# A change to a kernel

A Trainium2 kernel in raw Bass for eight cores. Each change is traced through the code before it is run; then its result is given, and at the end why.

## The inputs

From the reference program:

~~~python
kernel_name = 'mk_recurrent_d1_jaxref_1024_4e6351'
~~~

The reference program's inputs, by name, type and shape, before any split over the cores:

~~~text
L0_attn_x: float32 [2, 8192, 1024]
L0_attn_Wq: float32 [1024, 1024]
L0_attn_bq: float32 [1024]
L0_attn_Wk: float32 [1024, 1024]
L0_attn_bk: float32 [1024]
L0_attn_Wv: float32 [1024, 1024]
L0_attn_bv: float32 [1024]
L0_attn_Wo: float32 [1024, 1024]
L0_attn_bo: float32 [1024]
L0_ffn_W_fc: float32 [4096, 1024]
L0_ffn_ln_w: float32 [4096]
L0_ffn_ln_b: float32 [4096]
L0_ffn_W_proj: float32 [1024, 4096]
~~~

## The kernel

This version passes the check below. Parts that the changes do not touch are left out, as marked.

~~~python
import numpy as np
from contextlib import ExitStack
import ml_dtypes
import concourse.bass as bass
import concourse.mybir as mybir
F32 = mybir.dt.float32
BF16 = mybir.dt.bfloat16
AF = mybir.ActivationFunctionType
ALU = mybir.AluOpType
AXX = mybir.AxisListType.X
D = 1024
HP = 8
FF = 4096
HCN = FF // 128
SEQ = 8192
NG = SEQ // 512
OWN = SEQ // 4
LN_EPS = 1e-5
ABS_EPS = 1e-6
def build():
    nc = bass.Bass("TRN2", target_bir_lowering=False)
    def inp(name, shape, dt=F32):
        return nc.dram_tensor(name, shape, dt, kind="ExternalInput").ap()
# ... lines 24 to 40 left out
    y = nc.dram_tensor("y", [OWN, D], F32, kind="ExternalOutput").ap()
    K_dram = nc.dram_tensor("K_dram", [HP, 128, SEQ], BF16).ap()
    V_dram = nc.dram_tensor("V_dram", [HP, 128, 64 * 192], BF16).ap()
    xn_dram = nc.dram_tensor("xn_dram", [4, 128, 4096], BF16).ap()
    z_dram = nc.dram_tensor("z_dram", [HCN, 128, OWN], F32).ap()
    wp_dram = nc.dram_tensor("wp_dram", [HCN, 128, D], BF16).ap()
    es = ExitStack()
    def sb(name, shape, dt=F32):
        return es.enter_context(nc.sbuf_tensor(name, shape, dt))
    S = nc.alloc_semaphore
    identb = sb("identb", [128, 128], BF16)
    ones_f = sb("ones_f", [128, 128])
# ... lines 53 to 67 left out
    psS = [es.enter_context(nc.psum_tensor(f"psS{i}", [128, 1024], F32)) for i in range(2)]
    pb = [es.enter_context(nc.psum_tensor(f"pb{i}", [128, 512], F32)) for i in range(4)]
    esA = ExitStack()
    sbA = lambda name, shape, dt=F32: esA.enter_context(nc.sbuf_tensor(name, shape, dt))
# ... lines 72 to 94 left out
    acc1 = esW.enter_context(nc.sbuf_tensor("acc1", [128, D], F32))
    acc0 = esW.enter_context(nc.sbuf_tensor("acc0", [128, D], F32))
    zb = [esW.enter_context(nc.sbuf_tensor(f"zb{i}", [128, D], F32)) for i in range(3)]
    wo_sb = esW.enter_context(nc.sbuf_tensor("wo_sb", [128, 8 * D], BF16))
    esB = ExitStack()
    sbB = lambda name, shape, dt=F32: esB.enter_context(nc.sbuf_tensor(name, shape, dt))
    xn5 = sbB("xn5", [128, 4 * 4096], BF16)
    wfc = [sbB(f"wfc{i}", [128, D], BF16) for i in range(3)]
    zst = [sbB(f"zst{i}", [128, 512]) for i in range(4)]
    wfb = [sbB(f"wfb{i}", [128, D]) for i in range(2)]
    ta = sbB("ta", [128, D], BF16)
    tb = sbB("tb", [128, D], BF16)
    wpo = [sbB(f"wpo{i}", [128, D], BF16) for i in range(2)]
    free = sbB("free", [128, D], BF16)
    Ksb = sbB("Ksb", [128, SEQ], BF16)
    Vsb = sbB("Vsb", [128, 64 * 192], BF16)
    Pb = [sbB(f"Pb{i}", [128, 1024], BF16) for i in range(5)]
    rs = [sbB(f"rs{i}", [128, 512]) for i in range(2)]
    cx = [sbB(f"cx{i}", [128, 512]) for i in range(2)]
    ey = [sbB(f"ey{i}", [128, 512]) for i in range(2)]
    esB.close()
    esD = ExitStack()
    sbD = lambda name, shape, dt=F32: esD.enter_context(nc.sbuf_tensor(name, shape, dt))
    wpp = sbD("wpp", [128, HCN * D], BF16)
    hT = [sbD(f"hT{i}", [128, HCN * 256], BF16) for i in range(2)]
    t1 = [sbD(f"t1{i}", [128, 512]) for i in range(2)]
    hsq = [sbD(f"hsq{i}", [128, D], BF16) for i in range(2)]
# ... lines 122 to 126 left out
    meanc = sbD("meanc", [128, 16])
    negmu = sbD("negmu", [128, 16])
    varc = sbD("varc", [128, 16])
    rstdc = sbD("rstdc", [128, 16])
# ... lines 131 to 168 left out
    q_kv = [S(f"q_kv{i}") for i in range(4)]
    s_S = S("scores")
    s_ex = S("exps")
    s_mask = S("masked")
    s_r1 = S("pv_first_rounds")
    s_pv = S("pv")
    s_ue = S("unit_copied")
    s_sh = S("unit_halves_shifted")
    s_nr = S("unit_norm_steps")
    q_wf = [S("q_wf0"), S("q_wf1")]
    s_tn = S("ternary_steps")
    s_tern = S("ternary_done")
    q_wp = [S("q_wp0"), S("q_wp1")]
    q_xt = S("q_xt")
    s_fl = S("fc_low_half_done")
    s_f = S("fc_done")
    s_zc = S("fc_copied")
    q_z = [S(f"q_z{i}") for i in range(4)]
    q_w2 = S("q_w2")
    q_wo = S("q_wo")
    q_bo = S("q_bo")
    q_zb = [S(f"q_zb{i}") for i in range(3)]
    s_gelu = S("gelu_done")
    s_hsq = S("h_squared")
    s_ha = S("h_added")
    s_hqa = S("h2_summed")
    s_hr = S("h_sums_folded")
    s_cp = S("c_rows_pe")
    s_cc = S("c_rows_copied")
    s_st = S("h_stats_pe")
    s_sd = S("h_stats_dve")
    s_sa = S("h_stats_act")
    q_f = [S("q_f0"), S("q_f1")]
    s_pj = S("proj_done")
    s_t = S("t_steps")
    s_si = S("silu_done")
    s_wo = S("wo_done")
    s_o = S("out_steps")
    q_y = [S("q_y0"), S("q_y1")]
    KU = lambda g, p: 4 * g + 4 * (g // 4) + p
    QU = lambda s, p: 20 * s + 16 + p
    NU = 80
    NST = [16 * s + 10 for s in range(4)]
    UNITS = [(q, s) for q in range(8) for s in range(4)]
    G0 = [0]
    for q, s in UNITS:
        G0.append(G0[-1] + NST[s])
    NSTEP = G0[-1]
    def parts_of(s):
        d = 16 * s
        return ([[(kc, 0, 0)] for kc in range(d + 4)] +
                [[(d + 4 + i, 1, 0), (d + 12 + i, 3, 384)] for i in range(4)] +
                [[(d + 8 + i, 2, 0), (d + 9 + i, 2, 256)] for i in (0, 2)])
    STEPS = [(u, q, s, parts) for u, (q, s) in enumerate(UNITS) for parts in parts_of(s)]
    DIAG = [parts[0][0] >= 16 * s for (u, q, s, parts) in STEPS]
    NDIAG = [0]
    for d in DIAG:
        NDIAG.append(NDIAG[-1] + d)
    AV1 = [[] for _ in range(NSTEP + 4)]
    AV2 = [[] for _ in range(NSTEP + 4)]
    for G in range(NSTEP):
        u, k = STEPS[G][0], G - G0[STEPS[G][0]]
        at = G + 2 if u == 0 else max(G + 2, G0[u] + 4 + k // 2)
        AV1[at].append(G)
        AV2[at + 1].append(G)
    NB = 4 * HCN
    FILL0 = 64
    FILL = [0]
    hold = FILL0
    for G in range(NSTEP):
        k, n = G - G0[STEPS[G][0]], FILL[-1]
        if G < hold or k < 2 or 4 <= k < 7 or len(STEPS[G][3]) == 2:
            more = 0
        elif k < 4:
            more = 2 * k - 2
        else:
            more = 2
        more = min(more, 8 - n % 8, 8 * (NB + 1) - n)
        FILL.append(n + more)
        if more and (n + more) % 8 == 0:
            hold = G + 2
    assert FILL[-1] == 8 * (NB + 1)
    FDONE = [next(G for G in range(NSTEP) if FILL[G + 1] >= 8 * n + 16) for n in range(NB)]
    BLOCKS_AT = {G: [n for n in range(NB) if FDONE[n] == G] for G in set(FDONE)}
    NORM = {}
    at = 0
    for u in range(31):
        at = max(at, G0[u + 1] + 2)
        for i in range(14):
            NORM[at] = (u, i)
            at += 1
    PREP, ORDER = {}, []
    nf, np_, todo = 0, 0, []
    for G in range(NSTEP):
        if DIAG[G] or G in NORM:
            continue
        if not todo:
            if nf < HCN and nf <= np_ + 1 and (nf < 3 or G > FDONE[4 * (nf - 3) + 3] + 1):
                ORDER.append(nf)
                nf += 1
            elif np_ < HCN and np_ < nf:
                ORDER.append(HCN + np_)
                np_ += 1
            else:
                continue
            todo = [(len(ORDER) - 1, i) for i in range(3 if ORDER[-1] < HCN else 6)]
        PREP[G] = todo.pop(0)
    assert len(ORDER) == 64 and not todo
    TILE_AT = [ORDER.index(j) for j in range(64)]
    FREE_AT = {G0[4 * q + 3] + min(16 * r + 15, NST[3] - 1): (q + 1, r) for q in range(7) for r in range(4)}
    tr_ps = [psS[0][:, 0:512].bitcast(BF16), psS[0][:, 512:1024].bitcast(BF16)]
    kA, kB = psS[1][:, 0:512], psS[1][:, 512:1024]
    v0, v1 = pb[0], pb[1]
    ku, qu = pb[2], pb[3]
    cA, cB = pb[0], pb[1]
    fps = [pb[2], pb[3]]
    cps = [psS[0][:, 0:512], psS[0][:, 512:1024]]
    stp, sqp = pb[0], pb[1][:, 0:512]
    wop = [psS[1][:, 0:512], psS[1][:, 512:1024]]
    def proj_over(e):
        e.wait_ge(s_ind, NU)
        e.wait_ge(s_vev, 8 * NG)
        e.wait_ge(s_xo, NG)
        e.wait_ge(s_gabs, 64)
        e.wait_ge(s_uk, 2 * NG)
        e.wait_ge(s_bd, 4)
        e.wait_ge(s_gd, 3)
        e.wait_ge(q_ko[0], 16 * 32)
        e.wait_ge(q_ko[1], 16 * 32)
        e.wait_ge(q_vo[0], 16 * 8)
        e.wait_ge(q_vo[1], 16 * 8)
        e.wait_ge(q_xn, 16 * 4)
    def attn_over(e):
        e.wait_ge(s_pv, NSTEP)
        e.wait_ge(s_nr, 12 * 32)
    def ffn1_over(e):
        e.wait_ge(s_f, 4 * HCN)
        e.wait_ge(s_zc, 4 * HCN)
        for i in range(4):
            e.wait_ge(q_z[i], 16 * HCN)
    def prep_over(e):
        e.wait_ge(s_tern, 64)
        e.wait_ge(q_wp[0], 16 * 16)
        e.wait_ge(q_wp[1], 16 * 16)
    def sync_program(e):
        def load_x(g, sub):
            if g:
                e.wait_ge(s_xn, 4 * (g - 1) + sub + 1)
            r0 = 512 * g + 128 * sub
            e.dma_start(out=xt[:, sub * D:(sub + 1) * D], in_=x_kv[r0:r0 + 128, :]).then_inc(q_x[sub], 16)
        def load_tab(t):
            s, r = divmod(t, 5)
            if t >= 2:
                e.wait_ge(s_rope, 4 * (t - 1))
            src = tabq[s] if r == 4 else tabk[4 * s + r]
            e.dma_start(out=tab[t % 2][:], in_=src).then_inc(q_tab[t % 2], 16)
        def store_k(g, p):
            n = 4 * g + p
            e.wait_ge(s_rope, KU(g, p) + 1)
            e.dma_start(out=K_dram.rearrange("(r f) p c -> f p r c", f=4)[p][:, :, g * 512:(g + 1) * 512],
                        in_=kr[n % 2][:].rearrange("p (r c) -> p r c", r=2)).then_inc(q_ko[n % 2], 16)
# ... lines 330 to 362 left out
        def load_kv(q, r):
            e.dma_start(out=Ksb[:, 2048 * r:2048 * (r + 1)],
                        in_=K_dram[q, :, 2048 * r:2048 * (r + 1)]).then_inc(q_kv[r], 16)
            e.dma_start(out=Vsb[:, 16 * 192 * r:16 * 192 * (r + 1)],
                        in_=V_dram[q, :, 16 * 192 * r:16 * 192 * (r + 1)]).then_inc(q_kv[r], 16)
# ... lines 368 to 371 left out
        for G in range(NSTEP):
            for n in BLOCKS_AT.get(G, []):
                hc, tt = divmod(n, 4)
                e.wait_ge(s_zc, n + 1)
                e.dma_start(out=z_dram[hc, :, tt * 512:(tt + 1) * 512], in_=zst[n % 4][:]).then_inc(q_z[n % 4], 16)
            if G in FREE_AT:
                e.wait_ge(s_pv, G + 1)
# ... lines 379 to 381 left out
        for i in range(8):
            e.dma_start(out=wpp[:].rearrange("p (c n) -> p c n", c=HCN)[:, 4 * i:4 * i + 4, :],
                        in_=wp_dram.rearrange("c p n -> p c n")[:, 4 * i:4 * i + 4, :]).then_inc(q_w2, 16)
        def load_xf(tc):
            if tc >= 2:
                e.wait_ge(s_o, 8 * (tc - 1))
            e.dma_start(out=xf[tc % 2][:], in_=x_kv[tc * 512:tc * 512 + 128, :]).then_inc(q_f[tc % 2], 16)
# ... lines 389 to 399 left out
    def gpsimd_program(e):
# ... lines 401 to 413 left out
        e.dma_start(out=wsv(Wq_sb), in_=wv(Wq_p)).then_inc(q_wq, 16)
        e.memset(ones_f[:], 1.0)
        e.memset(ones_b[:], 1.0)
        for i in range(2):
            ms = e.memset(Vst[i][:].rearrange("p (c v) -> p c v", v=192)[:, :, 64:128], 1.0)
        ms.then_inc(s_const, 1)
        def load_g(j):
            if j >= 2:
                e.wait_ge(s_gabs, j - 1)
            src = WfT[j] if j < 32 else WpT[j - 32]
            e.dma_start(out=gt[j % 2][:], in_=src).then_inc(q_g[j % 2], 16)
        for g in range(NG):
            s, k = divmod(g, 4)
            e.wait_ge(s_xev, 4 * g + 1)
            if k == 0 and s >= 2:
                e.wait_ge(s_k, QU(s - 2, 3) + 1)
                e.wait_ge(q_xn, 16 * (s - 1))
            e.tensor_copy(out=xo[s % 2][:].rearrange("p (f t) -> p f t", f=8)[:, :, 128 * k:128 * (k + 1)],
                          in_=xnT[g % 2][:].rearrange("p (f t) -> p f t", f=8)[:, :, 0:128]).then_inc(s_xo, 1)
            if k == 3:
                e.wait_ge(s_xo, 4 * (s + 1))
                e.dma_start(out=xn_dram[s], in_=xo[s % 2][:]).then_inc(q_xn, 16)
            for j in range(4 * g, 4 * g + 4):
                load_g(j)
        proj_over(e)
        def load_w(n):
            j = ORDER[n]
            src = WfT[j] if j < HCN else WpT[j - HCN]
            e.dma_start(out=wfb[n % 2][:], in_=src).then_inc(q_wf[n % 2], 16)
        e.memset(acc1[:], 0.0)
        e.memset(acc0[:], 0.0).then_inc(s_const, 1)
        load_w(0)
        load_w(1)
        for n in range(64):
            e.wait_ge(s_tern, n + 1)
            if n + 2 < 64:
                load_w(n + 2)
            hc = ORDER[n] - HCN
            if hc >= 0:
                e.dma_start(out=wp_dram[hc], in_=wpo[hc % 2][:]).then_inc(q_wp[hc % 2], 16)
        e.dma_start(out=wo_sb[:].rearrange("p (c n) -> p c n", c=8),
                    in_=Wo.rearrange("(c p) n -> p c n", p=128)).then_inc(q_wo, 16)
        ffn1_over(e)
        ffn1_over(e)
        def load_z(k):
            b, i = divmod(k, 8)
            if k >= 3:
                e.wait_ge(s_gelu, k - 2)
            e.dma_start(out=zb[k % 3][:].rearrange("p (c t) -> p c t", c=4),
                        in_=z_dram.rearrange("c p t -> p c t")[:, 4 * i:4 * i + 4, 256 * b:256 * (b + 1)]
                        ).then_inc(q_zb[k % 3], 16)
# ... lines 465 to 468 left out
    def tensor_program(e):
        e.wait_ge(s_const, 2)
        def transpose_x(g, sub):
            w = 4 * g + sub
            e.wait_ge(s_xn, w + 1)
            if w >= 2:
                e.wait_ge(s_xev, w - 1)
            for fc in range(8):
                tr = e.transpose(tr_ps[w % 2][:, fc * 128:(fc + 1) * 128], xnb[w % 2][:, fc * 128:(fc + 1) * 128],
                                 identb[:])
            tr.then_inc(s_tr, 1)
        def project_k(g, p):
# ... lines 481 to 485 left out
            if u:
                e.wait_ge(s_kev, 2 * (u - 1) if p == 0 and g % 4 == 0 else 2 * u)
            for ab, bank in ((0, kA), (1, kB)):
                for fc in range(8):
                    c = fc * D + 256 * p + 128 * ab
                    mm = e.matmul(bank, Wk_sb[:, c:c + 128], xnT[g % 2][:, fc * 512:(fc + 1) * 512],
                                  start=(fc == 0), stop=(fc == 7))
            mm.then_inc(s_k, 1)
        def project_q(s, p):
            u = QU(s, p)
# ... lines 496 to 504 left out
            for ab in range(2):
                for fc in range(8):
                    c = fc * D + 256 * p + 128 * ab
                    mm = e.matmul(banks[ab], Wq_sb[:, c:c + 128], xo[s % 2][:, fc * 512:(fc + 1) * 512],
                                  start=(fc == 0), stop=(fc == 7))
            mm.then_inc(s_k, 1)
        def project_v(g, sub):
            v = 4 * g + sub
# ... lines 513 to 518 left out
            for fc in range(8):
                for half, bank in ((0, v0), (1, v1)):
                    mm = e.matmul(bank[:], xnT[g % 2][:, fc * 512 + sub * 128:fc * 512 + (sub + 1) * 128],
                                  Wv_sb[:, fc * D + 512 * half:fc * D + 512 * (half + 1)],
                                  start=(fc == 0), stop=(fc == 7))
            mm.then_inc(s_v, 1)
        def norms(u, p, bank):
            e.wait_ge(s_sq, u + 1)
            e.matmul(bank[:], ind_s[:, 128 * p:128 * (p + 1)], sq[u % 2][:, 0:512], start=(p == 0), stop=False)
            e.matmul(bank[:], ind_s[:, 512 + 128 * p:512 + 128 * (p + 1)], sq[u % 2][:, 512:1024],
                     start=False, stop=(p == 3)).then_inc(s_ind, 1)
# ... lines 530 to 570 left out
        e.wait_ge(s_bd, 2)
        e.matmul(pb[2][:, 0:16], ones_f[0:16, :], udiag[:], start=True, stop=True).then_inc(s_bp, 1)
        e.wait_ge(s_gd, 1)
        e.matmul(pb[3][:, 0:2], ones_f[:], gs2[:], start=True, stop=True).then_inc(s_gp, 1)
        proj_over(e)
        def scores(G):
            u, q, s, parts = STEPS[G]
            if G >= 2:
                e.wait_ge(s_ex, G - 1)
            if parts[0][0] == 16 * s:
                e.wait_ge(q_kv[s], 32 * (q + 1))
            b = psS[G % 2]
            qc = q * OWN + s * 512
            for kc, a, o in parts:
                w = 512 - 128 * a
                e.matmul(b[:, o:o + w], Ksb[0:64, 128 * kc:128 * (kc + 1)], Q_sb[0:64, qc + 128 * a:qc + 512],
                         start=True, stop=True)
                mm = e.matmul(b[:, 512 + o:512 + o + w], Ksb[64:128, 128 * kc:128 * (kc + 1)],
                              Q_sb[64:128, qc + 128 * a:qc + 512], start=True, stop=True, tile_position=(64, 0))
            mm.then_inc(s_S, 1)
        def weigh(H, kind, second):
            u, q, s, parts = STEPS[H]
            if not second:
# ... lines 594 to 597 left out
                if H == G0[u] and u:
                    e.wait_ge(s_ue, u)
            P = Pb[H % 5]
            first = H == G0[u] and not second
            for n, (kc, a, o) in enumerate(parts):
# ... lines 603 to 607 left out
                if kind == 0:
                    e.matmul(oA, wA[0:64], pA[0:64], start=first, stop=last)
                    mm = e.matmul(oB, wB[64:128], pB[64:128], start=first, stop=last, tile_position=(64, 0))
                else:
                    e.matmul(oB, wB[0:64], pB[0:64], start=first, stop=last)
                    mm = e.matmul(oA, wA[64:128], pA[64:128], start=first, stop=last, tile_position=(64, 0))
            mm.then_inc(s_pv if second else s_r1, 1)
        def ffn_low(n, fc):
            hc, tt = divmod(n, 4)
            if fc == 0:
                if hc == 0:
                    e.wait_ge(q_xt, 16 * 4)
                if tt == 0:
                    e.wait_ge(s_tern, TILE_AT[hc] + 1)
                if n >= 2:
                    e.wait_ge(s_zc, n - 1)
            mm = e.matmul(fps[n % 2][:], wfc[hc % 3][0:64, fc * 128:(fc + 1) * 128],
                          xn5[0:64, tt * 4096 + fc * 512:tt * 4096 + (fc + 1) * 512], start=(fc == 0), stop=False)
            if fc == 7:
                mm.then_inc(s_fl, 1)
        def ffn_high(n, fc):
            hc, tt = divmod(n, 4)
            if fc == 0:
                e.wait_ge(s_fl, n + 1)
            mm = e.matmul(fps[n % 2][:], wfc[hc % 3][64:128, fc * 128:(fc + 1) * 128],
                          xn5[64:128, tt * 4096 + fc * 512:tt * 4096 + (fc + 1) * 512], start=False, stop=(fc == 7),
                          tile_position=(64, 0))
            if fc == 7:
                mm.then_inc(s_f, 1)
        def ffn_slot(k):
            m, fc = divmod(k, 8)
            if m < NB:
                ffn_low(m, fc)
            if m:
                ffn_high(m - 1, fc)
        for G in range(NSTEP + 4):
            if G < NSTEP:
                scores(G)
            if AV1[G] + AV2[G] and AV1[G - 1]:
                e.wait_ge(s_r1, AV1[G - 1][-1] + 1)
            elif AV1[G] + AV2[G] and AV2[G - 1]:
                e.wait_ge(s_pv, AV2[G - 1][-1] + 1)
            for H in AV2[G]:
                weigh(H, G % 2, True)
            for H in AV1[G]:
                weigh(H, G % 2, False)
            if G < NSTEP:
                for k in range(FILL[G], FILL[G + 1]):
                    ffn_slot(k)
        e.wait_ge(s_ex, NSTEP)
        prep_over(e)
        for i, a in enumerate((acc1, acc1, acc0, acc0)):
            if i >= 2:
                e.wait_ge(s_cc, i - 1)
            e.matmul(cps[i % 2], ones_f[:], a[:, 512 * (i % 2):512 * (i % 2) + 512],
                     start=True, stop=True).then_inc(s_cp, 1)
        def out_proj(k):
            tc, half = divmod(k, 2)
            if k == 0:
                e.wait_ge(q_wo, 16)
            if k % 8 == 0:
                e.wait_ge(s_nr, 12 * (28 + tc // 4 + 1))
            if k >= 2:
                e.wait_ge(s_o, 4 * (k - 2) + 2)
            for cc in range(8):
                mm = e.matmul(wop[half], Q_sb[:, cc * OWN + tc * 128:cc * OWN + (tc + 1) * 128],
                              wo_sb[:, cc * D + half * 512:cc * D + (half + 1) * 512],
                              start=(cc == 0), stop=(cc == 7))
            mm.then_inc(s_wo, 1)
        def ffn_out(k):
            tc, half = divmod(k, 2)
            b = tc // 2
            if k == 0:
                e.wait_ge(q_w2, 16 * 8)
                e.wait_ge(s_zc, 4 * HCN)
            if k >= 2:
                e.wait_ge(s_t, 2 * k - 3)
            for hc in range(HCN):
                if k % 4 == 0 and hc % 4 == 0:
                    if k == 0 and hc:
                        sum_squares(hc // 4 - 1)
                    e.wait_ge(s_gelu, 8 * b + hc // 4 + 1)
                c = hc * 256 + (tc % 2) * 128
                mm = e.matmul(fps[half][:], hT[b % 2][:, c:c + 128],
                              wpp[:, hc * D + half * 512:hc * D + (half + 1) * 512],
                              start=(hc == 0), stop=(hc == HCN - 1))
            mm.then_inc(s_pj, 1)
        def sum_squares(k):
            i = k % 8
            e.wait_ge(s_hsq, k + 1)
            if i == 0 and k:
                e.wait_ge(s_hr, 2 * (k // 8))
            e.matmul(sqp, ones_b[:], hsq[k % 2][:, 0:512], start=(i == 0), stop=False)
            e.matmul(sqp, ones_b[:], hsq[k % 2][:, 512:1024], start=False, stop=(i == 7)).then_inc(s_hqa, 1)
        def stats(b):
            e.wait_ge(s_hr, 2 * (b + 1))
            if b == 0:
                e.wait_ge(s_ue, 32)
            else:
                e.wait_ge(s_sd, 4 * b)
            for t in range(2):
                c = 2 * b + t
                e.matmul(stp[:, c:c + 1], hs1[:, 128 * t:128 * (t + 1)], ones_f[:, 0:1], start=True, stop=True)
                e.matmul(stp[:, 16 + c:17 + c], hq1[:, 128 * t:128 * (t + 1)], ones_f[:, 0:1],
                         start=True, stop=False)
                mm = e.matmul(stp[:, 16 + c:17 + c], hq1[:, 256 + 128 * t:256 + 128 * (t + 1)], ones_f[:, 0:1],
                              start=False, stop=True)
            mm.then_inc(s_st, 1)
        out_proj(0)
        out_proj(1)
        for b in range(8):
            for i in range(4):
                ffn_out(4 * b + i)
                if b == 0 and i == 0:
                    sum_squares(7)
                if i == 0:
                    stats(b)
                if 4 * b + i >= 2:
                    out_proj(4 * b + i)
                if b + 1 < 8:
                    sum_squares(8 * b + 8 + 2 * i)
                    sum_squares(8 * b + 9 + 2 * i)
    def scalar_program(e):
        e.wait_ge(s_const, 2)
        def rstd(g):
            e.wait_ge(s_mv, 4 * (g + 1))
            if g:
                e.wait_ge(s_rst, g)
            if g >= 2:
                e.wait_ge(s_xn, 4 * (g - 1))
            e.activation(out=lnv[:], in_=mv[g % 2][:].rearrange("p (s k) -> p s k", k=2)[:, :, 1], func=AF.Ln,
                         bias=epscol[:]).then_inc(s_lnv, 1)
            e.wait_ge(s_lnv, g + 1)
            e.activation(out=rst[g % 2][:], in_=lnv[:], func=AF.Exp, scale=-0.5).then_inc(s_rst, 1)
        def copy_x(g, sub):
            w = 4 * g + sub
            e.wait_ge(s_tr, w + 1)
            if sub == 0 and g >= 2:
                e.wait_ge(s_xo, g - 1)
            e.copy(out=xnT[g % 2][:].rearrange("p (f t) -> p f t", f=8)[:, :, sub * 128:(sub + 1) * 128],
                   in_=tr_ps[w % 2].rearrange("p (f t) -> p f t", f=8)).then_inc(s_xev, 1)
        def copy_qk(u, p, banks, bias):
            e.wait_ge(s_k, u + 1)
            if u >= 2:
                e.wait_ge(s_m, u - 1)
            for ab in range(2):
                e.activation(out=kab[u % 2][:, 512 * ab:512 * (ab + 1)], in_=banks[ab], func=AF.Identity,
                             bias=bias[:, 2 * p + ab:2 * p + ab + 1]).then_inc(s_kev, 1)
        def copy_v(g, sub):
            v = 4 * g + sub
            e.wait_ge(s_v, v + 1)
            if sub == 0 and g >= 2:
                e.wait_ge(q_vo[g % 2], 16 * (g // 2))
            for half, bank in ((0, v0), (1, v1)):
                dst = Vst[g % 2][:].rearrange("p (q c k d) -> p q c k d", q=8, c=4, k=3)
                e.copy(out=dst[:, 4 * half:4 * half + 4, sub, 0:3:2, :],
                       in_=bank[:].rearrange("p (q k d) -> p q k d", q=4, k=2)).then_inc(s_vev, 1)
        def gabs(j):
            e.wait_ge(q_g[j % 2], 16 * (j // 2 + 1))
            if j:
                e.wait_ge(s_gabs, j)
            e.activation(out=gjunk[:], in_=gt[j % 2][:], func=AF.Abs, accum_out=gsum[:, j:j + 1]).then_inc(s_gabs, 1)
# ... lines 770 to 806 left out
        for G in range(NSTEP):
            q = STEPS[G][1]
            e.wait_ge(s_S, G + 1)
            if G >= 5:
                e.wait_ge(s_pv, G - 4)
            e.activation(out=Pb[G % 5][:], in_=psS[G % 2][:], func=AF.Exp, scale=0.125,
                         bias=bias8[:, q:q + 1]).then_inc(s_ex, 1)
        def gelu(k):
            b, i = divmod(k, 8)
            h = hT[b % 2][:, 1024 * i:1024 * (i + 1)]
            e.wait_ge(q_zb[k % 3], 16 * (k // 3 + 1))
            if i == 0 and b >= 2:
                e.wait_ge(s_pj, 4 * (b - 1))
                e.wait_ge(s_ha, 8 * (b - 1))
            e.activation(out=h, in_=zb[k % 3][:], func=AF.Gelu).then_inc(s_gelu, 1)
            if k == 0:
                e.wait_ge(s_pv, NSTEP)
            if k >= 2:
                e.wait_ge(s_hqa, k - 1)
            e.wait_ge(s_gelu, k + 1)
            e.activation(out=hsq[k % 2][:], in_=h, func=AF.Square).then_inc(s_hsq, 1)
        def rstd_h(b):
            e.wait_ge(s_sd, 4 * (b + 1))
            e.activation(out=varc[:, 2 * b:2 * b + 2], in_=varc[:, 2 * b:2 * b + 2], func=AF.Ln,
                         bias=epscol[:]).then_inc(s_sa, 1)
            e.wait_ge(s_sa, 2 * b + 1)
            e.activation(out=rstdc[:, 2 * b:2 * b + 2], in_=varc[:, 2 * b:2 * b + 2], func=AF.Exp,
                         scale=-0.5).then_inc(s_sa, 1)
        def gate(k):
            tc, half = divmod(k, 2)
            e.wait_ge(s_t, 2 * k + 2)
            if half == 0 and tc >= 2:
                e.wait_ge(q_y[tc % 2], 16 * (tc // 2))
            e.activation(out=out[tc % 2][:, 512 * half:512 * (half + 1)], in_=t1[k % 2][:], func=AF.Tanh,
                         scale=0.5).then_inc(s_si, 1)
        for k in range(8):
            gelu(k)
        e.wait_ge(s_nr, 12 * 32)
        for b in range(8):
            more = b + 1 < 8
            if more:
                gelu(8 * b + 8)
                gelu(8 * b + 9)
            rstd_h(b)
            if more:
                gelu(8 * b + 10)
                gelu(8 * b + 11)
            gate(4 * b)
            if more:
                gelu(8 * b + 12)
                gelu(8 * b + 13)
            gate(4 * b + 1)
            if more:
                gelu(8 * b + 14)
                gelu(8 * b + 15)
            gate(4 * b + 2)
            gate(4 * b + 3)
    def vector_program(e):
        e.wait_ge(s_const, 2)
        def stats(g):
            for sub in range(4):
                w = 4 * g + sub
                e.wait_ge(q_x[sub], 16 * (g + 1))
                if w >= 4:
                    e.wait_ge(s_mv, w - 3)
                for hf in range(2):
                    e.bn_stats(out=bst[:, 12 * sub + 6 * hf:12 * sub + 6 * hf + 6],
                               in_=xt[:, sub * D + 512 * hf:sub * D + 512 * (hf + 1)]).then_inc(s_bst, 1)
            for sub in range(4):
                w = 4 * g + sub
                e.wait_ge(s_bst, 2 * w + 2)
                if sub == 0 and g >= 2:
                    e.wait_ge(s_rst, g - 1)
                e.bn_aggr(out=mv[g % 2][:, 2 * sub:2 * sub + 2],
                          in_=bst[:, 12 * sub:12 * sub + 12]).then_inc(s_mv, 1)
        def normalise(g, sub):
            w = 4 * g + sub
            e.wait_ge(s_rst, g + 1)
            if w >= 2:
                e.wait_ge(s_tr, w - 1)
            e.tensor_scalar(out=xnb[w % 2][:], in0=xt[:, sub * D:(sub + 1) * D], scalar1=mv[g % 2][:, 2 * sub:2 * sub + 1],
                            scalar2=rst[g % 2][:, sub:sub + 1], op0=ALU.subtract, op1=ALU.mult).then_inc(s_xn, 1)
# ... lines 889 to 908 left out
        def rotate_k(g, p):
            n = 4 * g + p
            if n >= 2:
                e.wait_ge(q_ko[n % 2], 16 * (n // 2))
            rotate(KU(g, p), p, g + g // 4, kr[n % 2][:].rearrange("p (k t) -> p k t", k=2))
        def rotate_q(s, p):
            rotate(QU(s, p), p, 5 * s + 4,
                   Q_sb[:].rearrange("p (k f t) -> p f k t", k=2, f=4)[:, p, :, s * 512:(s + 1) * 512])
        def max_k(g):
            e.wait_ge(s_ind, KU(g, 3) + 1)
            e.reduce_max(uacc[:, 2:3], ku[0:16, :], axis=AXX).then_inc(s_uk, 1)
            e.wait_ge(s_uk, 2 * g + 1)
            e.tensor_max(uacc[:, 0:1], uacc[:, 0:1], uacc[:, 2:3]).then_inc(s_uk, 1)
        def max_q(s):
            e.wait_ge(s_ind, QU(s, 3) + 1)
            e.reduce_max(uacc[:, 3:4], qu[0:16, :], axis=AXX).then_inc(s_uq, 1)
            e.wait_ge(s_uq, 2 * s + 1)
            e.tensor_max(uacc[:, 1:2], uacc[:, 1:2], uacc[:, 3:4]).then_inc(s_uq, 1)
# ... lines 927 to 929 left out
        for g in range(NG):
            more = g + 1 < NG
            if more:
                stats(g + 1)
            rotate_k(g, 0)
            if g and g % 4 != 0:
                max_k(g - 1)
            if more:
# ... lines 938 to 959 left out
        e.wait_ge(s_bp, 1)
        e.reduce_max(bias8[:], pb[2][:, 0:16].rearrange("p (q h) -> p q h", h=2), axis=AXX).then_inc(s_bd, 1)
        e.wait_ge(s_gp, 1)
        e.tensor_scalar(out=thr[:, 0:2], in0=pb[3][:, 0:2], scalar1=0.5 / (D * FF), scalar2=0.5 * ABS_EPS,
                        op0=ALU.mult, op1=ALU.add).then_inc(s_gd, 1)
        e.wait_ge(s_gd, 2)
        e.tensor_scalar_mul(thr[:, 2:4], thr[:, 0:2], -1.0).then_inc(s_gd, 1)
        e.wait_ge(s_ba, 2)
        e.tensor_scalar_mul(bias8[:], bias8[:], -0.125).then_inc(s_bd, 1)
        proj_over(e)
        def ternary(n, i):
            j = ORDER[n]
            w, hc, b = j // HCN, j % HCN, n % 2
            c = 2 * sum(o < HCN for o in ORDER[:n]) + 5 * sum(o >= HCN for o in ORDER[:n])
            if i == 0:
                e.wait_ge(q_wf[b], 16 * (n // 2 + 1))
                if n:
                    e.wait_ge(s_tern, n)
                e.tensor_scalar(out=ta[:], in0=wfb[b][:], scalar1=thr[:, w:w + 1], scalar2=None,
                                op0=ALU.is_gt).then_inc(s_tn, 1)
            elif i == 1:
                e.tensor_scalar(out=tb[:], in0=wfb[b][:], scalar1=thr[:, 2 + w:3 + w], scalar2=None,
                                op0=ALU.is_lt).then_inc(s_tn, 1)
            elif i == 2 and w == 0:
                e.wait_ge(s_tn, c + 2)
                if hc >= 3:
                    e.wait_ge(s_f, 4 * (hc - 2))
                e.tensor_sub(wfc[hc % 3][:], ta[:], tb[:]).then_inc(s_tern, 1)
            elif i == 2:
                e.wait_ge(s_tn, c + 2)
                e.tensor_sub(ta[:], ta[:], tb[:]).then_inc(s_tn, 1)
            elif i == 3:
                if hc == 0:
                    e.wait_ge(s_const, 4)
                if hc >= 2:
                    e.wait_ge(q_wp[hc % 2], 16 * (hc // 2))
                e.wait_ge(s_tn, c + 3)
                e.tensor_scalar_mul(wpo[hc % 2][:], ta[:], lnwc[:, hc:hc + 1]).then_inc(s_tn, 1)
            elif i == 4:
                e.wait_ge(s_tn, c + 3)
                e.scalar_tensor_tensor(out=acc0[:], in0=ta[:], scalar=lnbc[:, hc:hc + 1], in1=acc0[:],
                                       op0=ALU.mult, op1=ALU.add).then_inc(s_tn, 1)
            else:
                e.wait_ge(s_tn, c + 4)
                e.tensor_add(acc1[:], acc1[:], wpo[hc % 2][:]).then_inc(s_tern, 1)
        def unit_copy(u):
            e.wait_ge(s_pv, G0[u + 1])
            if u >= 2:
                e.wait_ge(s_nr, 12 * (u - 1))
            e.tensor_copy(out=cx[u % 2][:], in_=cA[:])
            e.tensor_copy(out=ey[u % 2][:], in_=cB[:]).then_inc(s_ue, 1)
        def unit_end(u, i):
            q, s = UNITS[u]
            x, y, r = cx[u % 2], ey[u % 2], rs[u % 2]
            k, step = divmod(i - 2, 3)
            c = slice(128 * k, 128 * (k + 1))
            qc = q * OWN + s * 512 + 128 * k
            if i == 0:
                e.wait_ge(s_ue, u + 1)
                e.tensor_copy(out=r[0:64, :], in_=x[64:128, :])
                e.tensor_copy(out=r[64:128, :], in_=y[0:64, :]).then_inc(s_sh, 1)
            elif i == 1:
                e.wait_ge(s_sh, 2 * u + 1)
                e.tensor_copy(out=x[64:128, :], in_=y[64:128, :]).then_inc(s_sh, 1)
            elif step == 0:
                e.wait_ge(s_sh, 2 * u + 2)
                e.reciprocal(out=r[:, c], in_=r[:, c]).then_inc(s_nr, 1)
            elif step == 1:
                e.wait_ge(s_nr, 12 * u + i - 2)
                e.tensor_mul(x[:, c], x[:, c], r[:, c]).then_inc(s_nr, 1)
            else:
                e.wait_ge(s_nr, 12 * u + i - 2)
                e.tensor_scalar_add(Q_sb[:, qc:qc + 128], x[:, c], bvc[:, q:q + 1]).then_inc(s_nr, 1)
        def ffn_copy(n):
            e.wait_ge(s_f, n + 1)
            if n >= 4:
                e.wait_ge(q_z[n % 4], 16 * (n // 4))
            e.tensor_copy(out=zst[n % 4][:], in_=fps[n % 2][:]).then_inc(s_zc, 1)
        for G in range(NSTEP):
            u, q, s, parts = STEPS[G]
            for n in BLOCKS_AT.get(G, []):
                ffn_copy(n)
            if u and G == G0[u] + 1:
                unit_copy(u - 1)
            if DIAG[G]:
                kc, a, o = parts[-1]
                i, np2 = parts[0][0] % 4, len(parts)
                e.wait_ge(s_ex, G + 1)
                P = Pb[G % 5][:].rearrange("p (h t) -> p h t", h=2)
                if np2 == 1:
                    P = P[:, :, 0:128]
                    m = masks[:, 128 * i:128 * (i + 1)].rearrange("p (h t) -> p h t", h=1).broadcast_to([128, 2, 128])
                elif a == 3:
                    P = P.rearrange("p h (k t) -> p h k t", t=128)[:, :, 0:4:3, :]
                    m = masks[:, 128 * i:128 * (i + 1)].rearrange("p (h k t) -> p h k t", h=1, k=1
                                                                  ).broadcast_to([128, 2, 2, 128])
                else:
                    P = P.rearrange("p h (k t) -> p h k t", t=128)[:, :, 0:4:2, :]
                    m = masks[:, 128 * i:128 * (i + 2)].rearrange("p (h k t) -> p h k t", h=1, k=2
                                                                  ).broadcast_to([128, 2, 2, 128])
                e.tensor_mul(P, P, m).then_inc(s_mask, 1)
            if G in NORM:
                unit_end(*NORM[G])
            if G in PREP:
                ternary(*PREP[G])
        unit_copy(31)
        for i in range(14):
            unit_end(31, i)
        for i, d in enumerate((acc1, acc1, acc0, acc0)):
            e.wait_ge(s_cp, i + 1)
            e.tensor_copy(out=d[:, 512 * (i % 2):512 * (i % 2) + 512], in_=cps[i % 2]).then_inc(s_cc, 1)
        e.wait_ge(q_bo, 16)
        def add_h(k):
            b, i = divmod(k, 8)
            h = hT[b % 2][:, 1024 * i:1024 * (i + 1)]
            e.wait_ge(s_gelu, k + 1)
            if i == 0:
                if b:
                    e.wait_ge(s_hr, 2 * b)
                e.tensor_copy(out=hs[:], in_=h).then_inc(s_ha, 1)
            else:
                e.wait_ge(s_ha, k)
                e.tensor_add(hs[:], hs[:], h).then_inc(s_ha, 1)
        def fold(b):
            e.wait_ge(s_ha, 8 * (b + 1))
            if b:
                e.wait_ge(s_st, b)
            e.reduce_sum(hs1[:], hs[:].rearrange("p (c t) -> p t c", c=4), axis=AXX).then_inc(s_hr, 1)
            e.wait_ge(s_hqa, 8 * (b + 1))
            e.tensor_copy(out=hq1[:], in_=sqp).then_inc(s_hr, 1)
        def h_stats(b):
            c = slice(2 * b, 2 * b + 2)
            e.wait_ge(s_st, b + 1)
            e.tensor_scalar_mul(meanc[:, c], stp[:, 2 * b:2 * b + 2], 1.0 / FF).then_inc(s_sd, 1)
            e.wait_ge(s_sd, 4 * b + 1)
            e.tensor_scalar_mul(negmu[:, c], meanc[:, c], -1.0).then_inc(s_sd, 1)
            e.tensor_mul(meanc[:, c], meanc[:, c], meanc[:, c]).then_inc(s_sd, 1)
            e.wait_ge(s_sd, 4 * b + 3)
            e.scalar_tensor_tensor(out=varc[:, c], in0=stp[:, 16 + 2 * b:18 + 2 * b], scalar=1.0 / (128 * FF),
                                   in1=meanc[:, c], op0=ALU.mult, op1=ALU.subtract).then_inc(s_sd, 1)
        def gate_in(k):
            tc, half = divmod(k, 2)
            c = slice(512 * half, 512 * (half + 1))
            t = t1[k % 2]
            e.wait_ge(s_pj, k + 1)
            if k % 4 == 0:
                e.wait_ge(s_sa, 2 * (tc // 2 + 1))
            if k >= 2:
                e.wait_ge(s_o, 4 * (k - 1))
            e.scalar_tensor_tensor(out=t[:], in0=acc1[:, c], scalar=negmu[:, tc:tc + 1], in1=fps[half][:],
                                   op0=ALU.mult, op1=ALU.add).then_inc(s_t, 1)
            e.wait_ge(s_t, 2 * k + 1)
            e.scalar_tensor_tensor(out=t[:], in0=t[:], scalar=rstdc[:, tc:tc + 1], in1=acc0[:, c],
                                   op0=ALU.mult, op1=ALU.add).then_inc(s_t, 1)
        def gate_out(k):
            tc, half = divmod(k, 2)
            c = slice(512 * half, 512 * (half + 1))
            o, t = out[tc % 2], t1[k % 2]
            e.wait_ge(s_si, k + 1)
            e.scalar_tensor_tensor(out=o[:, c], in0=o[:, c], scalar=1.0, in1=t[:],
                                   op0=ALU.add, op1=ALU.mult).then_inc(s_o, 1)
            e.wait_ge(s_wo, k + 1)
            e.wait_ge(s_o, 4 * k + 1)
            e.tensor_add(t[:], wop[half], bob[:, c]).then_inc(s_o, 1)
            e.wait_ge(s_o, 4 * k + 2)
            e.tensor_mul(o[:, c], o[:, c], t[:]).then_inc(s_o, 1)
            if half == 0:
                e.wait_ge(q_f[tc % 2], 16 * (tc // 2 + 1))
            e.wait_ge(s_o, 4 * k + 3)
            e.scalar_tensor_tensor(out=o[:, c], in0=o[:, c], scalar=0.5, in1=xf[tc % 2][:, c],
                                   op0=ALU.mult, op1=ALU.add).then_inc(s_o, 1)
        for k in range(8):
            add_h(k)
        fold(0)
        for b in range(8):
            more = b + 1 < 8
            if more:
                add_h(8 * b + 8)
                add_h(8 * b + 9)
            h_stats(b)
            if more:
                add_h(8 * b + 10)
                add_h(8 * b + 11)
            gate_in(4 * b)
            gate_out(4 * b)
            if more:
                add_h(8 * b + 12)
                add_h(8 * b + 13)
            gate_in(4 * b + 1)
            gate_out(4 * b + 1)
            if more:
                add_h(8 * b + 14)
                add_h(8 * b + 15)
            gate_in(4 * b + 2)
            gate_out(4 * b + 2)
# ... lines 1155 to 1166 left out
BF = ml_dtypes.bfloat16
def kv_rows(m):
    rows = []
    for g in range(NG):
        for t in [m] + [i for i in range(4) if i != m]:
            rows.append(np.arange((4 * g + t) * 128, (4 * g + t + 1) * 128))
    return np.concatenate(rows)
def own_rows(m):
    return np.concatenate([np.arange((4 * g + m) * 128, (4 * g + m + 1) * 128) for g in range(NG)])
def eo_perm():
    i = np.arange(D // 2).reshape(4, 1, 128)
    return np.concatenate([2 * i, 2 * i + 1], axis=1).reshape(D)
def rope_tables(pos):
    i = np.arange(D // 2, dtype=np.float32)
    fc = np.power(np.float32(10000.0), -2.0 * i / np.float32(D)).astype(np.float32)
    n = len(pos) // 512
    ang = pos.astype(np.float32)[None, :] * fc[:, None]
    cs = np.stack([np.cos(ang), np.sin(ang)], axis=0).reshape(2, 4, 128, n, 512)
    return np.ascontiguousarray(cs.transpose(3, 2, 1, 0, 4)).reshape(n, 128, 4096).astype(BF)
# ... lines 1186 to 1219 left out
_CACHE = {}
def _get_nc():
    if "nc" not in _CACHE:
        _CACHE["nc"] = build()
    return _CACHE["nc"]
def kernel(**inputs):
    from concourse.bass_utils import run_bass_kernel_spmd
    nc = _get_nc()
    in_maps = [prep_core(inputs, c) for c in range(8)]
    res = run_bass_kernel_spmd(nc, in_maps, core_ids=list(range(8)))
    out = np.zeros((2, SEQ, D), np.float32)
    for c in range(8):
        b, m = divmod(c, 4)
        out[b][own_rows(m)] = res.results[c]["y"]
    return out
~~~

## The check

Each version is built for the chip and then run in the instruction-level simulator with its race detector on. The run must end, and the outputs must be finite and agree with the reference within bounds. A version can fail by a data race, a semaphore race, a deadlock, NaN or inf, wrong values, a read of memory that it has not written, or a refusal by the build. The simulator fills memory that was never written with NaN and refuses most reads of bytes that still belong to an earlier tile. The race detector takes semaphore waits and drains, with what follows from them, as order. Queue order serves between TensorE's matmuls and transposes, except in the row-tile case below; on another engine it does not order a compute instruction's write after an earlier compute instruction's read, whatever the distance. It also counts as data races, when nothing orders them, two engines on one PSUM bank and 32-partition quadrant, reads included; two matmuls from different row tiles of one tiling mode into one bank and quadrant; and two Pool instructions in which different Q7 cores both read or both write the same 16 partitions, the cores being counted from each operand's start partition. A wait on an engine's compute instruction covers its earlier compute instructions. Most reads of SBUF or PSUM bytes last written under another tensor's name are refused, padding included.

## Change 1, to the kernel above

~~~diff
--- before.py
+++ after.py
@@ -242,13 +242,14 @@
         elif k < 4:
             more = 2 * k - 2
         else:
-            more = 2
+            more = 2 if n % 16 < 8 or n % 8 in (0, 3, 6) else 1
         more = min(more, 8 - n % 8, 8 * (NB + 1) - n)
         FILL.append(n + more)
         if more and (n + more) % 8 == 0:
             hold = G + 2
     assert FILL[-1] == 8 * (NB + 1)
     FDONE = [next(G for G in range(NSTEP) if FILL[G + 1] >= 8 * n + 16) for n in range(NB)]
+    CROW_AT = {NSTEP - 50 + 8 * i: i for i in range(4)}
     BLOCKS_AT = {G: [n for n in range(NB) if FDONE[n] == G] for G in set(FDONE)}
     NORM = {}
     at = 0
@@ -258,9 +259,11 @@
             NORM[at] = (u, i)
             at += 1
     PREP, ORDER = {}, []
-    nf, np_, todo = 0, 0, []
+    nf, np_, todo, ends = 0, 0, [], []
     for G in range(NSTEP):
         if DIAG[G] or G in NORM:
+            continue
+        if not todo and len(ends) >= 2 and G < ends[-2] + 10:
             continue
         if not todo:
             if nf < HCN and nf <= np_ + 1 and (nf < 3 or G > FDONE[4 * (nf - 3) + 3] + 1):
@@ -273,6 +276,8 @@
                 continue
             todo = [(len(ORDER) - 1, i) for i in range(3 if ORDER[-1] < HCN else 6)]
         PREP[G] = todo.pop(0)
+        if not todo:
+            ends.append(G)
     assert len(ORDER) == 64 and not todo
     TILE_AT = [ORDER.index(j) for j in range(64)]
     FREE_AT = {G0[4 * q + 3] + min(16 * r + 15, NST[3] - 1): (q + 1, r) for q in range(7) for r in range(4)}
@@ -282,7 +287,7 @@
     ku, qu = pb[2], pb[3]
     cA, cB = pb[0], pb[1]
     fps = [pb[2], pb[3]]
-    cps = [psS[0][:, 0:512], psS[0][:, 512:1024]]
+    ops = [pb[2][:], pb[3][:], psS[0][:, 0:512], psS[0][:, 512:1024]]
     stp, sqp = pb[0], pb[1][:, 0:512]
     wop = [psS[1][:, 0:512], psS[1][:, 512:1024]]
     def proj_over(e):
@@ -640,6 +645,15 @@
                 ffn_low(m, fc)
             if m:
                 ffn_high(m - 1, fc)
+        def c_row(i):
+            if i == 0:
+                e.wait_ge(s_tern, 64)
+            e.wait_ge(s_zc, NB)
+            if i >= 2:
+                e.wait_ge(s_cc, i - 1)
+            a = (acc1, acc0)[i // 2]
+            e.matmul(fps[i % 2][:], ones_f[:], a[:, 512 * (i % 2):512 * (i % 2) + 512],
+                     start=True, stop=True).then_inc(s_cp, 1)
         for G in range(NSTEP + 4):
             if G < NSTEP:
                 scores(G)
@@ -654,13 +668,9 @@
             if G < NSTEP:
                 for k in range(FILL[G], FILL[G + 1]):
                     ffn_slot(k)
+            if G in CROW_AT:
+                c_row(CROW_AT[G])
         e.wait_ge(s_ex, NSTEP)
-        prep_over(e)
-        for i, a in enumerate((acc1, acc1, acc0, acc0)):
-            if i >= 2:
-                e.wait_ge(s_cc, i - 1)
-            e.matmul(cps[i % 2], ones_f[:], a[:, 512 * (i % 2):512 * (i % 2) + 512],
-                     start=True, stop=True).then_inc(s_cp, 1)
         def out_proj(k):
             tc, half = divmod(k, 2)
             if k == 0:
@@ -674,28 +684,32 @@
                               wo_sb[:, cc * D + half * 512:cc * D + (half + 1) * 512],
                               start=(cc == 0), stop=(cc == 7))
             mm.then_inc(s_wo, 1)
-        def ffn_out(k):
+        def ffn_out(k, groups):
             tc, half = divmod(k, 2)
             b = tc // 2
-            if k == 0:
-                e.wait_ge(q_w2, 16 * 8)
-                e.wait_ge(s_zc, 4 * HCN)
-            if k >= 2:
-                e.wait_ge(s_t, 2 * k - 3)
-            for hc in range(HCN):
-                if k % 4 == 0 and hc % 4 == 0:
-                    if k == 0 and hc:
-                        sum_squares(hc // 4 - 1)
-                    e.wait_ge(s_gelu, 8 * b + hc // 4 + 1)
-                c = hc * 256 + (tc % 2) * 128
-                mm = e.matmul(fps[half][:], hT[b % 2][:, c:c + 128],
-                              wpp[:, hc * D + half * 512:hc * D + (half + 1) * 512],
-                              start=(hc == 0), stop=(hc == HCN - 1))
-            mm.then_inc(s_pj, 1)
+            if groups[0] == 0:
+                if k == 0:
+                    e.wait_ge(q_w2, 16 * 8)
+                if k < 2:
+                    e.wait_ge(s_cc, k + 3)
+                if k >= 4:
+                    e.wait_ge(s_t, 2 * (k - 4) + 1)
+            for i in groups:
+                if k % 4 == 0:
+                    e.wait_ge(s_gelu, 8 * b + i + 1)
+                for hc in range(4 * i, 4 * i + 4):
+                    c = hc * 256 + (tc % 2) * 128
+                    mm = e.matmul(ops[k % 4], hT[b % 2][:, c:c + 128],
+                                  wpp[:, hc * D + half * 512:hc * D + (half + 1) * 512],
+                                  start=(hc == 0), stop=(hc == HCN - 1))
+            if groups[-1] == 7:
+                mm.then_inc(s_pj, 1)
         def sum_squares(k):
             i = k % 8
             e.wait_ge(s_hsq, k + 1)
-            if i == 0 and k:
+            if k == 0:
+                e.wait_ge(s_ue, 32)
+            elif i == 0:
                 e.wait_ge(s_hr, 2 * (k // 8))
             e.matmul(sqp, ones_b[:], hsq[k % 2][:, 0:512], start=(i == 0), stop=False)
             e.matmul(sqp, ones_b[:], hsq[k % 2][:, 512:1024], start=False, stop=(i == 7)).then_inc(s_hqa, 1)
@@ -715,15 +729,29 @@
             mm.then_inc(s_st, 1)
         out_proj(0)
         out_proj(1)
-        for b in range(8):
+        for i in range(8):
+            for k in range(4):
+                ffn_out(k, [i])
+            for k in ([0], [1], [2, 3], [4, 5], [6, 7], [], [], [])[i]:
+                sum_squares(k)
+            if i == 6:
+                stats(0)
+                sum_squares(8)
+                sum_squares(9)
+        sum_squares(10)
+        sum_squares(11)
+        out_proj(2)
+        sum_squares(12)
+        sum_squares(13)
+        out_proj(3)
+        sum_squares(14)
+        sum_squares(15)
+        for b in range(1, 8):
             for i in range(4):
-                ffn_out(4 * b + i)
-                if b == 0 and i == 0:
-                    sum_squares(7)
-                if i == 0:
+                ffn_out(4 * b + i, list(range(8)))
+                if i == 1:
                     stats(b)
-                if 4 * b + i >= 2:
-                    out_proj(4 * b + i)
+                out_proj(4 * b + i)
                 if b + 1 < 8:
                     sum_squares(8 * b + 8 + 2 * i)
                     sum_squares(8 * b + 9 + 2 * i)
@@ -845,12 +873,9 @@
         for b in range(8):
             more = b + 1 < 8
             if more:
-                gelu(8 * b + 8)
-                gelu(8 * b + 9)
+                for k in range(8, 12):
+                    gelu(8 * b + k)
             rstd_h(b)
-            if more:
-                gelu(8 * b + 10)
-                gelu(8 * b + 11)
             gate(4 * b)
             if more:
                 gelu(8 * b + 12)
@@ -1035,6 +1060,10 @@
             if n >= 4:
                 e.wait_ge(q_z[n % 4], 16 * (n // 4))
             e.tensor_copy(out=zst[n % 4][:], in_=fps[n % 2][:]).then_inc(s_zc, 1)
+        def c_copy(i):
+            a = (acc1, acc0)[i // 2]
+            e.wait_ge(s_cp, i + 1)
+            e.tensor_copy(out=a[:, 512 * (i % 2):512 * (i % 2) + 512], in_=fps[i % 2][:]).then_inc(s_cc, 1)
         for G in range(NSTEP):
             u, q, s, parts = STEPS[G]
             for n in BLOCKS_AT.get(G, []):
@@ -1062,12 +1091,11 @@
                 unit_end(*NORM[G])
             if G in PREP:
                 ternary(*PREP[G])
+            if G - 1 in CROW_AT:
+                c_copy(CROW_AT[G - 1])
         unit_copy(31)
         for i in range(14):
             unit_end(31, i)
-        for i, d in enumerate((acc1, acc1, acc0, acc0)):
-            e.wait_ge(s_cp, i + 1)
-            e.tensor_copy(out=d[:, 512 * (i % 2):512 * (i % 2) + 512], in_=cps[i % 2]).then_inc(s_cc, 1)
         e.wait_ge(q_bo, 16)
         def add_h(k):
             b, i = divmod(k, 8)
@@ -1106,7 +1134,7 @@
                 e.wait_ge(s_sa, 2 * (tc // 2 + 1))
             if k >= 2:
                 e.wait_ge(s_o, 4 * (k - 1))
-            e.scalar_tensor_tensor(out=t[:], in0=acc1[:, c], scalar=negmu[:, tc:tc + 1], in1=fps[half][:],
+            e.scalar_tensor_tensor(out=t[:], in0=acc1[:, c], scalar=negmu[:, tc:tc + 1], in1=ops[k % 4],
                                    op0=ALU.mult, op1=ALU.add).then_inc(s_t, 1)
             e.wait_ge(s_t, 2 * k + 1)
             e.scalar_tensor_tensor(out=t[:], in0=t[:], scalar=rstdc[:, tc:tc + 1], in1=acc0[:, c],
@@ -1134,12 +1162,9 @@
         for b in range(8):
             more = b + 1 < 8
             if more:
-                add_h(8 * b + 8)
-                add_h(8 * b + 9)
+                for k in range(8, 12):
+                    add_h(8 * b + k)
             h_stats(b)
-            if more:
-                add_h(8 * b + 10)
-                add_h(8 * b + 11)
             gate_in(4 * b)
             gate_out(4 * b)
             if more:
~~~

### Trace

1. Hunks in order.
- `FILL`: odd octets of ffn slots (n%16≥8) slow down to 2,1,2,1,2 per step. `CROW_AT` = four steps from NSTEP-50, 8 apart.
- `PREP`: a new tile may not start before `ends[-2] + 10`; `ends` records tile ends.
- `cps` removed; `ops` = pb2, pb3, two halves of psS[0].
- `c_row` on TensorE inside the step loop, into `fps[i%2]`; waits `s_tern` 64, `s_zc` 128, `s_cc`; increments `s_cp`. The old block with `prep_over` is removed.
- `ffn_out(k, groups)` writes `ops[k%4]`; waits on `s_cc`, `s_t`, `s_gelu`. `sum_squares(0)` gains `s_ue` 32.
- The TensorE tail is reordered; `gelu`/`add_h` are regrouped 8..11 ahead.
- VectorE: `c_copy` at G-1 in `CROW_AT`; the old copies after `unit_end(31)` are removed; `gate_in` reads `ops[k%4]`.

2. Step counts. NST = 10, 26, 42, 58, so 136 steps per q and NSTEP = 1088. In q, with B = 136q, units start at B, B+10, B+36, B+78. `CROW_AT` = 1038, 1046, 1054, 1062.

3. Does `FILL` still reach 1032? Normal steps give an even octet 4 steps plus a hold and an odd octet 5 plus a hold, so 11 steps per 16 slots. Two-part steps, k<2 and k=4..6 give none; k=2,3 give 2 and 4, capped at the octet.
- G=64..71: n = 2,4,6,8, hold, 10, 11, 13. At 80, 81: 15, 16. From 85 on: 24 after 88, 32 after 94, n=32 at 96, then +16 every 11 steps; 82 after 129.
- q1: 88 after 139, 94 after 149, 112 after 164, 118 after 175, 160 after 207, 166 after 217, 232 after 265.
- q2: 238 after 275; 240 at 284 (285 held); 260 after 301; 264 at 311; 306 after 343; 312 at 353; 378 after 401.
- q3: 384 at 411, 390 at 421, 408 at 436, 410 and 414 at 446 and 447, 416 at 451, hold at 452, next slot at 453.
Carried on in the same way, 1032 is reached at G=1011, in unit 30. The assert holds, and all ffn blocks finish before 1038.

4. Which steps are free for `PREP`? `DIAG` is k≥16s in each unit. `NORM` for q≥1 occupies B+2..B+29, B+38..B+51, B+80..B+93. Free offsets: 36, 37, 52..67, 78, 79, 94..125 (q0 also has 10, 11).

5. `PREP` by hand, F = Wf tile, P = Wp tile, with `G < ends[-2] + 10` skipping.
- q0: F0 10,11,36; F1 37,52,53; P0 54–59; F2 63–65; P1 78,79,94–97; P2 98–103 (F3 not allowed, FDONE[3]=99); F3 107–109; P3 113–118; F4 123–125.
- q1 (B=136): F5 172,173,188; P4 189–194; F6 198–200; P5 214,215,230–233; F7 234–236; P6 243–248; F8 249–251; P7 258–261 and then 308, 309.
- q2 (B=272): F9 324–326; P8 327–332; F10 336–338; P9 350,351,366–369; F11 370–372; P10 379–384; F12 385–387; P11 394–397 and then 444, 445.
- q3 (B=408): 446–459 are `NORM`, so F13 falls at 460–462.
The pattern repeats with four F and four P per q. In q7 (B=952): F31 at 1050–1052, P30 at 1059–1064, P31 at offsets 113–118, G=1065–1070. `len(ORDER) == 64 and not todo` holds, so the builder's assert passes.

6. Is each Wf tile ready when TensorE asks for it? `ffn_low` has `if tt == 0: e.wait_ge(s_tern, TILE_AT[hc] + 1)`. Tile 9 begins at slot 288, G=332, and is done at vector step 326: in order. Tile 12 begins at slot 384, G=420, done at 387: in order. Tile 13 begins at slot 8·52 = 416, G=453, but its `tensor_sub` is at vector step 462. `TILE_AT[13]` = 13+12 = 25, so the wait is for `s_tern` 26; at step 445 the count is 25.

7. A late place in the static list need not hang if VectorE can run ahead. Vector steps 445..455: `unit_copy(13)` at 445 waits `s_pv` 444, and H=443 has AV1 at 445 and AV2 at 446, both issued by TensorE before 453. `NORM` 446..459 uses VectorE semaphores. `ffn_copy(50)` at FDONE[50]=451 needs `s_f` 51, given by slot 415 at 451. No `DIAG` occurs before 476. So VectorE reaches step 456.

8. Step 456: `FDONE[51]` is the first G with FILL[G+1] ≥ 424; slots 416..423 are placed at 453..456, so it is 456. There `ffn_copy(51)` does `e.wait_ge(s_f, n + 1)` = 52. That increment is on `ffn_high(51, 7)`, slot 423 on TensorE, behind `ffn_low(52, 0)` of slot 416, which waits `s_tern` 26. VectorE issues in order, and tile 13's three instructions sit after step 456 on its queue. TensorE waits on VectorE and VectorE on TensorE. The Trainium skill says VectorE is strict FIFO and matmuls stay in program order, so neither steps past its wait. No other engine increments `s_tern` or `s_f` in the printed code. This is a deadlock.

9. The `c_row` hunk, on its own. `c_row(0)` on TensorE at 1038 waits `s_tern` 64, and step 5 puts the 64th tile's end at vector step 1070. VectorE at step 1039 meets `c_copy(0)`, which waits `s_cp` 1 from `c_row(0)`. That is a second cycle, independent of the first.

10. PSUM in the tail. pb2 and pb3 are reused after `s_cc` 3 and 4 in `ffn_out(0)` and `ffn_out(1)`; psS[0] after `s_ex` NSTEP. `ops[k%4]` reuse at k≥4 waits `s_t` 2(k-4)+1, the instruction that read that bank in `gate_in(k-4)`. `sqp` on pb1 now waits `s_ue` 32, after `unit_copy(31)`. These close.

11. Removed waits: `prep_over` on TensorE. `acc1` and `acc0` need only `s_tern` 64, and TensorE reads `wpp` after `q_w2`; the part of `sync_program` just before that load is left out and not judged. `acc0` for `gate_in` is covered through `s_sa`, reached from `s_sd` on VectorE after the copies. Closed.

12. Weighing. The asserts at build time hold, and shapes and operands are of kinds already in use. The first fault met is the cycle at TensorE step 453 and VectorE step 456, fixed by the static schedule, hence certain; the cycle at 1038/1039 lies behind it. No tail hazard is reached. The forecast is that the run stops without finishing.

Verdict before the run: it deadlocks (chance of passing: 4 in 100).

### Result

The version deadlocked.

~~~text
DeadlockException: Deadlock detected!
simulate(): machine quiescent with 5 timeline(s) still parked — deadlock:
  Core 0: DVE waits for PE, PE waits for DVE.
  Core 0: DVE is stuck at I-26552 (EventSemaphore, just before kernel.py:1062): fc_done (Sem165) is 51 and must be >= 52. PE I-9777 (Matmult, kernel.py:637) would add 1, but comes 45 instructions after I-9732, where PE is stuck; 76 more instructions would add to it.
  Core 0: PE is stuck at I-9732 (EventSemaphore, just before kernel.py:629): ternary_done (Sem160) is 25 and must be >= 26. DVE I-26572 (TensorTensor, kernel.py:1012) would add 1, but comes 20 instructions after I-26552, where DVE is stuck; 38 more instructions would add to it.
  Core 0: SP is stuck at I-537 (EventSemaphore, just before kernel.py:381): fc_copied (Sem166) is 51 and must be >= 52. DVE I-26554 (TensorCopy, kernel.py:1062) would add 1, but comes 2 instructions after I-26552, where DVE is stuck; 76 more instructions would add to it.
  Core 0: PL is stuck at I-29170 (EventSemaphore, just before kernel.py:447): ternary_done (Sem160) is 25 and must be >= 26. DVE I-26572 (TensorTensor, kernel.py:1012) would add 1, but comes 20 instructions after I-26552, where DVE is stuck; 38 more instructions would add to it.
  Core 0: ACT is stuck at I-21512 (EventSemaphore, just before kernel.py:840): scores (Sem149) is 454 and must be >= 455. PE I-9741 (Matmult, kernel.py:593) would add 1, but comes 9 instructions after I-9732, where PE is stuck; 633 more instructions would add to it.
~~~

## Trying a fix

Steps 7 and 8 found this cycle: PE lacks `ternary_done` 26, DVE lacks `fc_done` 52, tile 13 ending at 462. Step 9's cycle shares the source, `ends[-2] + 10`. Spacing 6 still separates tiles but ends tile 13 at 392 and the 64th at 934.

~~~diff
--- before.py
+++ after.py
@@ -264,5 +264,5 @@
         if DIAG[G] or G in NORM:
             continue
-        if not todo and len(ends) >= 2 and G < ends[-2] + 10:
+        if not todo and len(ends) >= 2 and G < ends[-2] + 6:
             continue
         if not todo:
~~~

Recounted over all units, every Wf tile now ends before TensorE needs it; the closest are tile 9 (324 against 332) and tile 28 (871 against 887). All 64 end before `c_row(0)` at 1038. The tail's waits count through without a cycle. The remaining risk is the tail, never yet run: `add_h(0)` no longer follows the old `s_cc` chain after `unit_end(31)`, and the place of `hs` is not printed. A pass is likely. Chance of passing: 84 in 100.

The patched version passed the check.

The pass confirms that spacing 6 removes both cycles and that the tail runs clean in the simulator; the patched version was not run on a chip. It cures the fault and gives up four steps of spacing between a tile's start and the end of the tile two before it. Lifting the gate only where a deadline is near, that of `c_row(0)` included, might also serve; it was not run. "the closest are tile 9 (324 against 332) and tile 28" is false: tile 23 ends at 732 against 742, and tile 14 at 461 against 475.

## Why change 1 failed

Each engine's wait holds its later instructions: the Trainium skill has VectorE as strict FIFO and matmuls in program order, and the code fixes both lists when it is built. So a weight tile has to stand on VectorE ahead of any wait whose count comes from behind that tile's first slot. Before the change nothing delayed a tile beyond the free steps, the turn-taking of Wf and Wp tiles and the `FDONE` limit. A chip would hang too (not run).

The trace in hindsight. Step 8 decided it, on the slot counts of step 3 and the tile places of step 5.

The failing run settles the first cycle. It did not reach the second, of step 9. The patched version cannot have that one: its 64th tile ends at step 934, before `c_row(0)` at 1038 and `c_copy(0)` at 1039.

The failing run did not test steps 10 and 11. The patched version ran the tail through and passed, which agrees with both steps, though the omitted part of `sync_program` stays unread.

To carry over. When a static schedule delays a producer on one in-order queue, list for each consumer the step that needs it, and check that no wait placed before the producer depends on work queued behind that consumer.
